# A change to a kernel

A Trainium2 kernel in raw Bass. Each change is traced through the code before it is run; then its result is given, and at the end why.

## The inputs

From the reference program:

~~~python
kernel_name = 'mk_seq_postln_d2_jaxref_r8_0b02cb'
~~~

The reference program's inputs, by name, type and shape:

~~~text
L0_attn_x: float32 [32, 256, 128]
L0_attn_W_in: float32 [256, 128]
L0_attn_conv_w: float32 [128, 4]
L0_attn_conv_b: float32 [128]
L0_attn_W_dt: float32 [128, 128]
L0_attn_b_dt: float32 [128]
L0_attn_A_log: float32 [128, 16]
L0_attn_Bp: float32 [128, 16]
L0_attn_Cp: float32 [128, 16]
L0_attn_Dp: float32 [128]
L0_attn_W_out: float32 [128, 128]
L0_ffn_w1_w: float32 [512, 128]
L0_ffn_w1_s: float32 [512]
L0_ffn_w2_w: float32 [512, 128]
L0_ffn_w2_s: float32 [512]
L0_ffn_h1_w: float32 [512, 512]
L0_ffn_h1_s: float32 [512]
L0_ffn_h2_w: float32 [512, 512]
L0_ffn_h2_s: float32 [512]
L0_ffn_w3_w: float32 [128, 512]
L0_ffn_w3_s: float32 [128]
L1_attn_Wq: float32 [128, 1024]
L1_attn_Wk: float32 [128, 1024]
L1_attn_Wv: float32 [128, 1024]
L1_attn_W_pre_th: float32 [16, 16]
L1_attn_W_post_th: float32 [16, 16]
L1_attn_mem_k: float32 [16, 4, 64]
L1_attn_mem_v: float32 [16, 4, 64]
L1_attn_head_scale_params: float32 [1, 16, 1, 1]
L1_attn_Wg: float32 [128, 1024]
L1_attn_bg: float32 [1024]
L1_attn_Wo: float32 [1024, 128]
L1_ffn_w1_w: float32 [512, 128]
L1_ffn_w1_s: float32 [512]
L1_ffn_w2_w: float32 [512, 128]
L1_ffn_w2_s: float32 [512]
L1_ffn_h1_w: float32 [512, 512]
L1_ffn_h1_s: float32 [512]
L1_ffn_h2_w: float32 [512, 512]
L1_ffn_h2_s: float32 [512]
L1_ffn_w3_w: float32 [128, 512]
L1_ffn_w3_s: float32 [128]
~~~

## The kernel

This version passes the check below. Parts that the changes do not touch are left out, as marked.

~~~python
from contextlib import ExitStack
import numpy as np
import concourse.bass as bass
from concourse import mybir
F32 = mybir.dt.float32
ALU = mybir.AluOpType
ACT = mybir.ActivationFunctionType
AXIS = mybir.AxisListType
P = 128
SEQS, SEQ = 32, 256
STATES, TAPS = 16, 4
HID = 512
HC = HID // P
HEADS, DH, MEM, TOPK = 16, 64, 4, 64
INNER = HEADS * DH
IC = INNER // P
KEYS = MEM + SEQ
QG = P // HEADS
GROUPS = SEQ // QG
QUADS = GROUPS // 4
# ... lines 21 to 27 stand in the diff
def seen_by(group):
    return MEM + QG * (group + 1)
class Room:
    def __init__(self, nc, ctx):
        self.nc, self.ctx = nc, ctx
    def sem(self, name):
        return self.ctx.enter_context(self.nc.semaphore(name))
    def sems(self, name, n):
        return [self.sem(f"{name}{i}") for i in range(n)]
    def sb(self, name, shape):
        return self.ctx.enter_context(self.nc.sbuf_tensor(name, shape, F32))
    def sbs(self, name, shape, n):
        return [self.sb(f"{name}{i}", shape) for i in range(n)]
class Root:
    STEPS = 4
# ... lines 43 to 45 left out
        self.stepped = sems.sem(name + "_stepped")
    def act_guess(self, act, k, v, y, t):
        act.activation(t, v, ACT.Ln).then_inc(self.logged, 1)
        act.wait_ge(self.logged, k + 1)
        act.activation(y, t, ACT.Exp, scale=-0.5).then_inc(self.guessed, 1)
    def pool_step(self, pool, k, v, y, t):
        pool.wait_ge(self.guessed, k + 1)
        pool.tensor_tensor(t, y, y, ALU.mult).then_inc(self.stepped, 1)
        pool.wait_ge(self.stepped, 4 * k + 1)
        pool.tensor_tensor(t, t, v, ALU.mult).then_inc(self.stepped, 1)
        pool.wait_ge(self.stepped, 4 * k + 2)
        pool.tensor_scalar(t, t, -0.5, 1.5, ALU.mult, ALU.add).then_inc(self.stepped, 1)
        pool.wait_ge(self.stepped, 4 * k + 3)
        pool.tensor_tensor(y, y, t, ALU.mult).then_inc(self.stepped, 1)
class Norm:
    def __init__(self, room, sems, name, meanmat, ident, after=None):
        self.cen, self.sq = room.sb(name + "_cen", [P, SEQ]), room.sb(name + "_sq", [P, SEQ])
        self.var, self.rs, self.t = (room.sb(f"{name}_{n}", [P, 2]) for n in ("var", "rs", "t"))
        self.meanmat, self.ident = meanmat, ident
        self.base = 0
# ... lines 66 to 116 left out
    def __init__(self, room, sems, name, banks, after=None):
        self.name = name
        self.banks = banks
        self.base = 0
# ... lines 121 to 175 left out
    def pe_hidden(self, pe, layer, m, src, made, ready=None):
# ... lines 177 to 184 left out
    def pe_h1(self, pe, k, m):
        k += self.base
        self.pe_hidden(pe, "h1", m, self.a, self.h1_made, (self.gated, 2 * k) if m == 0 else None)
    def act_h1(self, act, k, half):
        k += self.base
        act.wait_ge(self.h1_made, 2 * k + half + 1)
        o = self.banks["h1"][half]
        for m in range(2):
            mm = 2 * half + m
            last = act.activation(self.b[:, mm, :], o[:, m * SEQ:(m + 1) * SEQ], ACT.Gelu, scale=self.scale(2, mm))
        last.then_inc(self.h1_kept, 1)
    def pe_h2(self, pe, k, m):
        k += self.base
        self.pe_hidden(pe, "h2", m, self.b, self.h2_made, (self.h1_kept, 2 * k) if m == 0 else None)
    def act_h2(self, act, k, half):
        k += self.base
        act.wait_ge(self.h2_made, 2 * k + half + 1)
        o = self.banks["h2"][half]
        for m in range(2):
            mm = 2 * half + m
            last = act.activation(self.a[:, mm, :], o[:, m * SEQ:(m + 1) * SEQ], ACT.Gelu, scale=self.scale(3, mm))
        last.then_inc(self.h2_kept, 1)
# ... lines 207 to 219 left out
class Shared:
    def __init__(self, nc, ctx, d):
        room = self.room = Room(nc, ctx)
        self.d = d
        self.bank = [ctx.enter_context(nc.psum_tensor(f"bank{i}", [P, 512], F32)) for i in range(8)]
        self.x_mid = nc.dram_tensor("x_mid", [P, SEQS * SEQ], F32).ap()
        self.weights0_in, self.weights1_in = room.sem("weights0_in"), room.sem("weights1_in")
        self.ident, self.meanmat = room.sb("w_ident", [P, P]), room.sb("w_meanmat", [P, P])
# ... lines 228 to 236 left out
        self.f1 = Ffn(room, room, "f1", {k: bank[6:8] for k in ("w1", "w2", "h1", "h2", "w3")}, self.f0)
# ... lines 238 to 247 left out
def mixer_phase(nc, sh, ctx):
    d, bank, ident = sh.d, sh.bank, sh.ident
    sems, room = sh.room, Room(nc, ctx)
# ... lines 251 to 285 left out
    PERIODS = SEQS + 4
    def seq(b):
        return 0 <= b < SEQS
# ... lines 289 to 549 left out
def attention_phase(nc, sh, ctx, out):
    d, bank, ident = sh.d, sh.bank, sh.ident
    sems, room = sh.room, Room(nc, ctx)
    f1 = sh.f1
    f1.hidden(room)
    SLOT, PERIODS, KM = 8, SEQS + 2, HEADS * MEM
    BEATS = QUADS * SLOT
# ... lines 557 to 559 left out
    ROW = [sum(width(k) for k in range(g)) for g in range(GROUPS + 1)]
    ROW[GROUPS - 2:GROUPS] = ROW[GROUPS - 2] + KEYS, ROW[GROUPS - 2]
    T8 = room.sbs("T8_", [P, ROW[GROUPS]], 2)
    def pair_scores(b, g):
        at = min(ROW[g], ROW[g + 1])
        return T8[b % 2][:, at:at + min(2 * width(g), 512)]
    def scores(b, g, a=0, z=None):
        z = seen_by(g) if z is None else z
        return T8[b % 2][:, ROW[g] + a:ROW[g] + z]
    QUAD = [(30 - 2 * i, 31 - 2 * i, 2 * i, 2 * i + 1) for i in range(QUADS)]
# ... lines 570 to 582 stand in the diff
    v_tails = nc.dram_tensor("v_tails", [P, INNER], F32).ap()
    N1 = SEQ - (HALF - 1) * QG
    AT0, AT1 = room.sb("AT0", [P, HEADS, SEQ]), room.sb("AT1", [P, HEADS, N1])
# ... lines 586 to 593 stand in the diff
    peak, total, share = (room.sbs(n, [P, 4], 2) for n in ("peak", "total", "share"))
    r2, r3, x_c = room.sb("r2", [P, SEQ]), room.sb("r3", [P, SEQ]), room.sb("x_c", [P, SEQ])
    x_d = room.sbs("x_d", [P, SEQ], 2)
    hh = room.sb("hh", [P, 2 * IC])
    mkv = room.sb("mkv", [KM, 4])
    nc_ = Norm(room, sems, "nc", sh.meanmat, ident, sh.na)
    nd = Norm(room, sems, "nd", sh.meanmat, ident, sh.nb)
# ... lines 601 to 603 left out
    regrouped = [sems.sems(f"regrouped{blk}_", 4) for blk in range(2)]
    zeroed, pre_ready, mk_stage, memk_ready, wo_ready = (sems.sem(n) for n in
                                                         ("zeroed", "pre_ready", "mk_stage", "memk_ready", "wo_ready"))
    mk_root, q_root, k_root = Root(sems, "mk"), Root(sems, "q"), Root(sems, "k")
# ... lines 608 to 632 stand in the diff
        for b in range(2):
            sp.wait_ge(sh.mid_out[b], 16 * (SEQS // 2))
# ... lines 635 to 641 left out
        def regroup(b, blk):
            sp.wait_ge(s_kept, S_ALL * b + S_BEFORE[blk] + len(S_PIECES[blk]))
# ... lines 644 to 674 left out
    def tensor(pe):
# ... lines 676 to 688 left out
        def q_piece(b, c2):
            x = xb[b % NXB]
            o = FRONT[c2 % 2]
            if c2 >= 2:
                pe.wait_ge(q_kept, IC // 2 * b + c2 - 1)
            for c in range(2):
                at = (2 * c2 + c) * P
                last = pe.matmul(o[:, c * SEQ:(c + 1) * SEQ], sh.wq[:, at:at + P], x[:, MEM:], start=True, stop=True)
            last.then_inc(q_made, 1)
        def q_sum(b, c2):
# ... lines 699 to 706 left out
        def q_turn(b):
            pe.wait_ge(qn_made, b + 1)
            for t in range(2):
                last = pe.transpose(Q_TURN[:, t * HEADS:(t + 1) * HEADS], qn[:, t * P:(t + 1) * P], ident[0:HEADS, 0:HEADS])
            last.then_inc(q_turned, 1)
        def k_piece(b, t, f):
            x = xb[b % NXB]
            if t == 0 and f == 0:
                pe.wait_ge(x_loaded[b % NXB], 16 * (b // NXB + 1))
# ... lines 716 to 722 stand in the diff
            pe.wait_ge(k_scaled, 4 * b + 2 * t + c4 + 1)
            if t or c4:
# ... lines 725 to 747 stand in the diff
            if k % 2 == 0:
                pe.wait_ge(regrouped[blk][k // 2], 64 * (b + 1))
            if n:
                pe.wait_ge(t_kept, n)
            pe.matmul(MIX[:, 0:pair.shape[-1]], pre[:], pair, start=True, stop=True).then_inc(premixed, 1)
        def mix_back(b, i, j):
# ... lines 754 to 761 left out
            if g >= HALF:
                m = min(width(g), 2 * P) - P
                last = pe.matmul(at1[0:m, j * P:(j + 1) * P], scores(b, g, P, P + m), posts[j][:], start=True, stop=True)
            if g in (HALF - 1, GROUPS - 1):
                c = P if g == HALF - 1 else 2 * P
# ... lines 767 to 773 stand in the diff
                pe.wait_ge(v_kept, len(WV) * (b + 1))
# ... lines 775 to 787 stand in the diff
                if c in (0, IC - 2):
                    pe.wait_ge(ctx_gated, IC // 2 * b + (3 if c == 0 else 4))
                last = pe.matmul(BACK[0][:, 0:SEQ], sh.wo[:, c, :], gate[:, c, :], start=c == 0, stop=c == IC - 1)
# ... lines 791 to 797 left out
        def g_piece(b, c2):
            o = FRONT[c2 % 2]
            if c2 < 2 and seq(b + 1):
                pe.wait_ge(q_kept, IC // 2 * (b + 1) + c2 + 3)
            if c2 >= 2:
                pe.wait_ge(g_kept, IC // 2 * b + c2 - 1)
            for c in range(2):
                at = (2 * c2 + c) * P
                last = pe.matmul(o[:, c * SEQ:(c + 1) * SEQ], sh.wg[:, at:at + P], xb[b % NXB][:, MEM:], start=True, stop=True)
            last.then_inc(g_made, 1)
# ... lines 808 to 877 stand in the diff
                    for k in range(PAIRS):
                        if PREMIX_BEAT[blk][k] == t and seq(f):
                            premix(f, blk, k)
    def scalar(act):
# ... lines 882 to 885 left out
        act.activation(sq[0][0:KM, 0:DH], sh.mk[:, 0:DH], ACT.Square).then_inc(mk_stage, 1)
        act.wait_ge(mk_stage, 3)
        mk_root.act_guess(act, 0, mkv[:, 1:2], mkv[:, 3:4], mkv[:, 2:3])
        act.wait_ge(tail_stage, 1)
        act.activation(V_tail[:, 0:512], bank[1][:], ACT.Copy)
# ... lines 891 to 912 stand in the diff
                           K_TURN[:].rearrange("p (c t) -> p c t", c=4), ACT.Copy).then_inc(k_kept, 1)
# ... lines 914 to 927 stand in the diff
        def q_guess(b):
            act.wait_ge(q_clipped, b + 1)
            q_root.act_guess(act, b, q_sq[:], rq[:], q_t[:])
        def s_keep(b, blk, piece):
            n = S_BEFORE[blk] + piece
            act.wait_ge(s_made, S_ALL * b + n + 1)
            if n == 0:
                act.wait_ge(q_root.stepped, Root.STEPS * (b + 1))
# ... lines 936 to 945 left out
        def t_keep(b, blk, k):
            pair = pair_scores(b, PREMIX[blk][2 * k])
            act.wait_ge(premixed, 2 * PAIRS * b + PAIRS * blk + k + 1)
            act.activation(pair, MIX[:, 0:pair.shape[-1]], ACT.Copy).then_inc(t_kept, 1)
        def at_keep(b, i):
# ... lines 951 to 956 left out
            q0, two = big * QG, 2 * QG
# ... lines 958 to 964 left out
            if i == QUADS - 1:
                act.activation(AT1[0:MEM, :, 0:QG], turn(at1[0:MEM, 2 * P:3 * P]), ACT.Copy).then_inc(at_kept, 1)
        def v_keep(b, n):
            t, f = WV[n]
            act.wait_ge(v_made, len(WV) * b + n + 1)
            act.activation(V[:, t, f * 512:(f + 1) * 512], BACK[n % 2][:], ACT.Copy).then_inc(v_kept, 1)
        def g_keep(b, c2):
            act.wait_ge(g_made, IC // 2 * b + c2 + 1)
            for c in range(2):
                cc = 2 * c2 + c
                last = act.activation(gate[:, cc, :], FRONT[c2 % 2][:, c * SEQ:(c + 1) * SEQ], ACT.Tanh,
                                      bias=hh[:, IC + cc:IC + cc + 1], scale=0.5)
            last.then_inc(g_kept, 1)
# ... lines 978 to 1054 stand in the diff
                            t_keep(f, blk, k)
    def vector(dve):
        for s in sh.mixed_end:
# ... lines 1058 to 1060 left out
        dve.tensor_reduce(mkv[:, 0:1], sq[0][0:KM, 0:DH], AXIS.X, ALU.add).then_inc(mk_stage, 1)
        dve.wait_ge(mk_stage, 2)
        dve.tensor_scalar(mkv[:, 1:2], mkv[:, 0:1], NORM_EPS ** 2, None, ALU.max).then_inc(mk_stage, 1)
        dve.wait_ge(mk_root.stepped, Root.STEPS)
        dve.tensor_scalar(sq[1][0:KM, 0:P], sh.mk[:], mkv[:, 3:4], None, ALU.mult).then_inc(mk_stage, 1)
        dve.wait_ge(mk_stage, 5)
        for half in range(2):
            rows = slice(half * DH, (half + 1) * DH)
            src = bank[0][rows, 0:KM].rearrange("p (c two m) -> p c two m", two=2, m=MEM)[:, :, half, :]
            dve.tensor_copy(kT[rows, :, 0:MEM], src).then_inc(memk_ready, 1)
        dve.tensor_scalar(hh[:], sh.hv[:], 0.5, None, ALU.mult).then_inc(mk_stage, 1)
        dve.wait_ge(mk_stage, 6)
        for c in range(IC):
            last = dve.tensor_scalar(sh.wo[:, c, :], sh.wo[:, c, :], hh[:, c:c + 1], None, ALU.mult)
        last.then_inc(wo_ready, 1)
        dve.wait_ge(mixes_in, 16 * 2 * QG)
# ... lines 1077 to 1083 stand in the diff
            dve.reciprocal(share[k % 2][:], total[k % 2][:]).then_inc(shared, 1)
        def cut(b, i, j, turned_at):
            nonlocal count
            k, g = QUADS * b + i, QUAD[i][j]
# ... lines 1088 to 1124 stand in the diff
            k = QUADS * b + i
            for j, g in enumerate(QUAD[i]):
                if j % 2 == 0:
                    dve.wait_ge(masked, HALF * b + PAIR_AT[g] + 1)
                dve.max(top[k % 2][:, j, :], scores(b, g)).then_inc(ranked, 1)
                firsts[j] = count = count + 1
# ... lines 1131 to 1138 stand in the diff
                pair = [cut(b, i, j, at[j]) for j in (j0, j0 + 1)]
                while pair:
                    left = []
                    for one in pair:
                        if next(one, "ended") != "ended":
# ... lines 1144 to 1168 stand in the diff
                dve.wait_ge(g_kept, IC // 2 * (b + 1))
            view = gate[:, 2 * c2:2 * c2 + 2, :].rearrange("p c t -> p (c t)")
            dve.scalar_tensor_tensor(out=view, in0=view, scalar=1.0, in1=BACK[c2 % 2][:], op0=ALU.add,
                                     op1=ALU.mult).then_inc(ctx_gated, 1)
        for p in range(PERIODS):
            f, r, a = p, p - 1, p - 2
            for t in range(BEATS):
                slot, u = divmod(t, SLOT)
                if seq(r):
                    if u == 0:
                        ranking, steps, done = rank(r, slot), rank_steps(slot), 0
                    while done < steps * (u + 1) // SLOT:
                        next(ranking)
# ... lines 1182 to 1223 stand in the diff
        for b in range(2):
# ... lines 1225 to 1231 stand in the diff
        last.then_inc(zeroed, 1)
        mk_root.pool_step(pool, 0, mkv[:, 1:2], mkv[:, 3:4], mkv[:, 2:3])
        pool.wait_ge(mixes_in, 16 * 2 * QG)
        def share_posts(k):
            pool.wait_ge(shared, k + 1)
            if k:
# ... lines 1238 to 1248 stand in the diff
            at = ROW[g] + seen_by(g) - QG
            apart = ROW[g + 1] + seen_by(g + 1) - QG - at
            for one in range(2):
                at1 = at + one * apart
                last = pool.tensor_tensor(T8[b % 2][:, at1:at1 + QG], T8[b % 2][:, at1:at1 + QG], sh.mask[:], ALU.add)
            last.then_inc(masked, 1)
# ... lines 1255 to 1278 stand in the diff
                        if PREMIX_BEAT[blk][k] == t and seq(f):
                            hide(f, blk, k)
# ... lines 1281 to 1342 left out
~~~

## The check

Each version is built for the chip and then run in the instruction-level simulator with its race detector on. The run must end, and the outputs must be finite and agree with the reference within bounds. A version can fail by a data race, a semaphore race, a deadlock, NaN or inf, wrong values, a read of memory that it has not written, or a refusal by the build. The simulator fills memory that was never written with NaN and refuses most reads of bytes that still belong to an earlier tile.

## Change 1, to the kernel above

~~~diff
--- before.py
+++ after.py
@@ -21,7 +21,8 @@
 QK_SCALE = 10.0
 LN_EPS = 1e-5
 NORM_EPS = 1e-12
-MASKED = float(np.finfo(np.float32).min)
+LOWEST = float(np.finfo(np.float32).min)
+MASKED, CUT = LOWEST / 2, LOWEST * 0.45
 HALF = GROUPS // 2
 W_LO, W_HI = MEM + P, KEYS
 EXP_LN, SILU, GELU = "natural_log_exp_and_others", "silu_and_others", "gelu_and_others"
@@ -570,13 +571,13 @@
     PREMIX = [list(range(HALF)), [g for i in range(QUADS) for g in (30 - 2 * i, 31 - 2 * i)]]
     PAIR_AT = {g: (blk * HALF + k) // 2 for blk in range(2) for k, g in enumerate(PREMIX[blk])}
     SN = room.sb("SN", [P, HEADS, KEYS])
-    qz = room.sb("qz", [P, HEADS, SEQ])
+    qT = room.sb("qT", [P, IC, SEQ])
     kT = room.sb("kT", [P, IC, KEYS])
-    ktok = room.sb("ktok", [P, INNER])
+    ktok = room.sbs("ktok", [P, INNER], 2)
     sq = room.sbs("sq", [P, 512], 2)
     qn = room.sb("qn", [HEADS, SEQ])
     q_sq, q_t, rq = (room.sb(n, [P, 2 * HEADS]) for n in ("q_sq", "q_t", "rq"))
-    k_sq, k_t, rk = (room.sb(n, [P, HEADS]) for n in ("k_sq", "k_t", "rk"))
+    k_sq, k_t, rk = (room.sbs(n, [P, HEADS], 2) for n in ("k_sq", "k_t", "rk"))
     V, V2 = room.sb("V", [P, 2, INNER]), room.sb("V2", [MEM, INNER])
     gate = room.sb("gate", [P, IC, SEQ])
     x_tail, V_tail = gate[:, 0, 0:SEQS * MEM], SN[:].rearrange("p h t -> p (h t)")[:, 0:INNER]
@@ -586,8 +587,8 @@
     AT2 = room.sb("AT2", [MEM, HEADS, QG])
     NXB = 3
     xb = room.sbs("xb", [P, MEM + SEQ], NXB)
-    E = room.sbs("E", [P, KEYS], 4)
-    W = room.sbs("W", [P, KEYS], 2)
+    off = room.sbs("off", [P, KEYS], 4)
+    W = room.sbs("W", [P, KEYS], 4)
     neg = room.sbs("neg", [P, P], 2)
     posts = room.sbs("posts", [P, P], 4)
     top = room.sbs("top", [P, 4, 8], 2)
@@ -608,25 +609,58 @@
     q_made, q_squared, q_kept, q_summed = (sems.sem(n) for n in ("q_made", "q_squared", "q_kept", "q_summed"))
     qn_made, q_turned, q_clipped = (sems.sem(n) for n in ("qn_made", "q_turned", "q_clipped"))
     k_made, k_squared, k_reduced, k_clipped = (sems.sem(n) for n in ("k_made", "k_squared", "k_reduced", "k_clipped"))
+    k_raw, k_folded = sems.sem("k_raw"), sems.sem("k_folded")
     k_scaled, k_turned, k_kept = (sems.sem(n) for n in ("k_scaled", "k_turned", "k_kept"))
     s_made, s_kept = sems.sem("s_made"), sems.sem("s_kept")
     premixed, t_kept, masked = sems.sem("premixed"), sems.sem("t_kept"), sems.sem("masked")
     ranked, peaked, turned, e_made, shared = (sems.sem(n) for n in ("ranked", "peaked", "turned", "e_made", "shared"))
+    limited, off_made, cut_made = sems.sems("limited", 4), sems.sem("off_made"), sems.sem("cut_made")
     posts_made, back_mixed, at_kept = sems.sem("posts_made"), sems.sem("back_mixed"), sems.sem("at_kept")
     v_made, v_kept, g_made, g_kept = (sems.sem(n) for n in ("v_made", "v_kept", "g_made", "g_kept"))
     attended, ctx_gated, wo_made, r2_made = (sems.sem(n) for n in ("attended", "ctx_gated", "wo_made", "r2_made"))
     KEPT = [sum(3 + (k in (0, QUADS - 1)) for k in range(i)) for i in range(QUADS + 1)]
     AT_KEEPS = KEPT[QUADS]
-    S_PIECES = [[range(h, min(h + 3, HEADS)) for h in range(0, HEADS, 3)], [range(h, h + 1) for h in range(HEADS)]]
+    S_PIECES = [[range(h + half, min(h + 6, HEADS), 2) for h in range(0, HEADS, 6) for half in range(2)],
+                [range(h, h + 1) for h in range(HEADS)]]
     S_BEFORE = (0, len(S_PIECES[0]))
     S_ALL = len(S_PIECES[0]) + len(S_PIECES[1])
-    PREMIX_BEAT = [list(range(35, 51, 2)), [51, 53, 54, 56, 57, 59, 60, 62]]
+    PREMIX_BEAT = [list(range(36, 52, 2)), [51, 53, 54, 56, 57, 59, 60, 62]]
     PAIRS = HALF // 2
     FRONT, MIX, ATB, BACK = bank[0:3], bank[3], bank[4:6], bank[6:8]
     K_TURN, Q_SUMS, Q_TURN = FRONT[2], FRONT[2], FRONT[2]
     WV = [(t, f) for t in range(2) for f in range(2)]
     TURNED = [g for g in range(GROUPS) if seen_by(g) > TOPK and seen_by(g) - TOPK + 1 < TOPK]
     WHOLE = [g for g in range(GROUPS) if seen_by(g) <= TOPK]
+    CUTS = [[i for i in range(QUADS) if QUAD[i][j] not in WHOLE] for j in range(4)]
+    def limit(g):
+        below = seen_by(g) - TOPK + 1
+        return (True, below) if below < TOPK else (False, TOPK)
+    def rank_steps(i, wide_only=False):
+        n = 5
+        for g in QUAD[i][:2] if wide_only else QUAD[i]:
+            if g not in WHOLE:
+                turn, nth = limit(g)
+                n += turn + 2 * ((nth - 1) // 8)
+        return n
+    def cuts_before(b, i, j):
+        order = [QUAD[x][y] for x in range(QUADS) for y in range(4) if QUAD[x][y] not in WHOLE]
+        return b * len(order) + order.index(QUAD[i][j])
+    WIDE_CUT = [-(-rank_steps(i, True) * SLOT // rank_steps(i)) for i in range(QUADS)]
+    WIDE_EXP = [u + 1 for u in WIDE_CUT]
+    NARROW_CUT, NARROW_EXP, SHARE = SLOT, SLOT + 2, SLOT + 4
+    MIX_BACK = [[SLOT * i + SLOT + 5 + j // (2 if i == QUADS - 1 else 1) for j in range(4)] for i in range(QUADS)]
+    AT_KEEP = [beats[-1] + 1 for beats in MIX_BACK]
+    ATTEND, GATE, WO, R2 = (8, 10, 11, 13), (9, 11, 12, 14), 15, 16
+    Q, Q_SUM, Q_KEPT, QT, Q_CLIP, Q_ROOT = (15, 16, 18, 20), (17, 18, 20, 21), 22, 23, 24, 27
+    MEAN1, CEN1, VAR1, LIFT1, SPREAD1, END1 = 17, 18, 19, 20, 22, 24
+    GATES, S_SET, X_SET = (22, 22, 24, 25), 22, 26
+    W1, W2, GATED, H1, H1_KEPT, H2, H2_KEPT = 24, 26, (27, 28), 29, (31, 33), 36, (38, 40)
+    W3, R3, MEAN2, CEN2, VAR2, LIFT2, SPREAD2, END2 = 42, 45, 46, 47, 48, 49, 51, 53
+    V_BEATS = (52, 54, 57, 60)
+    S0, S1 = (28, 30, 32), 41
+    def whose(p, t, beat):
+        b = p - 1 - (beat // BEATS)
+        return b if beat % BEATS == t and 0 <= b < SEQS else None
     def seq(b):
         return 0 <= b < SEQS
     def sync(sp):
@@ -716,7 +750,7 @@
                 if b:
                     pe.wait_ge(s_kept, S_ALL * b)
             if t:
-                pe.wait_ge(k_scaled, 4 * b + f + 1)
+                pe.wait_ge(k_raw, 4 * b + f + 1)
             pe.matmul(FRONT[f][:], x[:, MEM + t * P:MEM + (t + 1) * P], sh.wk[:, f * 512:(f + 1) * 512],
                       start=True, stop=True).then_inc(k_made, 1)
         def k_turn(b, t, c4):
@@ -725,23 +759,25 @@
                 pe.wait_ge(k_kept, 4 * b + 2 * t + c4)
             for c in range(4):
                 at = (4 * c4 + c) * P
-                last = pe.transpose(K_TURN[:, c * P:(c + 1) * P], ktok[:, at:at + P], ident[:])
+                last = pe.transpose(K_TURN[:, c * P:(c + 1) * P], ktok[t][:, at:at + P], ident[:])
             last.then_inc(k_turned, 1)
         def score(b, blk, piece):
             n = S_BEFORE[blk] + piece
-            o = FRONT[n % 3]
             if n == 0:
                 pe.wait_ge(q_clipped, b + 1)
                 pe.wait_ge(q_kept, IC // 2 * (b + 1))
                 if b:
                     pe.wait_ge(g_kept, IC // 2 * b)
-            if n >= 3:
-                pe.wait_ge(s_kept, S_ALL * b + n - 2)
+            if n >= 2:
+                pe.wait_ge(s_kept, S_ALL * b + n - 1)
             w = W_LO if blk == 0 else W_HI
-            for j, h in enumerate(S_PIECES[blk][piece]):
-                last = pe.matmul(o[:, j * w:(j + 1) * w], qz[:, h, blk * P:(blk + 1) * P], kT[:, h // 2, 0:w],
-                                 start=True, stop=True)
-            last.then_inc(s_made, 1)
+            for j, even in enumerate(S_PIECES[blk][piece]):
+                for half in range(2):
+                    rows = slice(half * DH, (half + 1) * DH)
+                    last = pe.matmul(FRONT[(n + half) % 3][:, j * w:(j + 1) * w], qT[rows, even // 2, blk * P:(blk + 1) * P],
+                                     kT[rows, even // 2, 0:w], start=True, stop=True)
+                    if j == len(S_PIECES[blk][piece]) - 1:
+                        last.then_inc(s_made, 1)
         def premix(b, blk, k):
             pair = pair_scores(b, PREMIX[blk][2 * k])
             n = 2 * PAIRS * b + PAIRS * blk + k
@@ -767,7 +803,7 @@
                 last = pe.matmul(at1[0:MEM, 2 * P:3 * P], scores(b, g, c, c + MEM), posts[j][:], start=True, stop=True)
             last.then_inc(back_mixed, 1)
         def attend(b, c2):
-            o = BACK[c2 % 2]
+            o, cols = BACK[c2 % 2], lambda h: slice(h * DH, (h + 1) * DH)
             if c2 == 0:
                 pe.wait_ge(at_kept, AT_KEEPS * (b + 1))
                 pe.wait_ge(memv_in, 32 * (b + 1))
@@ -775,13 +811,13 @@
             if c2 >= 2:
                 pe.wait_ge(ctx_gated, IC // 2 * b + c2 - 1)
             for c in range(2):
-                for half in range(2):
-                    h = 2 * (2 * c2 + c) + half
-                    out_ = o[half * DH:(half + 1) * DH, c * SEQ:(c + 1) * SEQ]
-                    cols = slice(h * DH, (h + 1) * DH)
-                    pe.matmul(out_, V[:, 0, cols], AT0[:, h, :], start=True, stop=False)
-                    pe.matmul(out_[:, SEQ - N1:SEQ], V[:, 1, cols], AT1[:, h, :], start=False, stop=False)
-                    last = pe.matmul(out_[:, SEQ - QG:SEQ], V2[:, cols], AT2[:, h, :], start=False, stop=True)
+                tiles = [(o[half * DH:(half + 1) * DH, c * SEQ:(c + 1) * SEQ], 2 * (2 * c2 + c) + half) for half in range(2)]
+                for out_, h in tiles:
+                    pe.matmul(out_, V[:, 0, cols(h)], AT0[:, h, :], start=True, stop=False)
+                for out_, h in tiles:
+                    pe.matmul(out_[:, SEQ - N1:SEQ], V[:, 1, cols(h)], AT1[:, h, :], start=False, stop=False)
+                for out_, h in tiles:
+                    last = pe.matmul(out_[:, SEQ - QG:SEQ], V2[:, cols(h)], AT2[:, h, :], start=False, stop=True)
             last.then_inc(attended, 1)
         def project_out(b):
             for c in range(IC):
@@ -808,70 +844,66 @@
         for p in range(PERIODS):
             f, r, a = p, p - 1, p - 2
             for t in range(BEATS):
-                slot, u = divmod(t, SLOT)
                 if t in (0, 1) and seq(f):
                     k_piece(f, 0, t)
-                if t in (2, 3) and seq(a):
-                    mix_back(a, QUADS - 1, 2 * (t - 2))
-                    mix_back(a, QUADS - 1, 2 * (t - 2) + 1)
-                if 12 <= t < 16 and seq(r):
-                    mix_back(r, 0, t - 12)
-                if slot >= 2 and 2 <= u < 6 and seq(r):
-                    mix_back(r, slot - 1, u - 2)
+                if t in ATTEND and seq(a):
+                    attend(a, ATTEND.index(t))
+                for i in range(QUADS):
+                    for j in range(4):
+                        if (b := whose(p, t, MIX_BACK[i][j])) is not None:
+                            mix_back(b, i, j)
                 if t in (7, 8) and seq(f):
                     k_turn(f, 0, t - 7)
-                    k_piece(f, 1, t - 7)
-                if t in (6, 8, 10, 11) and seq(a):
-                    attend(a, (6, 8, 10, 11).index(t))
-                if t in (14, 15) and seq(f):
-                    k_turn(f, 1, t - 14)
-                if t == 13 and seq(a):
+                if t in (2, 3) and seq(f):
+                    k_piece(f, 1, t - 2)
+                if t in (12, 13) and seq(f):
+                    k_turn(f, 1, t - 12)
+                if t == WO and seq(a):
                     project_out(a)
-                if t in (15, 16, 18, 20) and seq(f):
-                    q_piece(f, (15, 16, 18, 20).index(t))
-                if t in (17, 18, 20, 21) and seq(f):
-                    q_sum(f, (17, 18, 20, 21).index(t))
-                if t == 16 and seq(a):
+                if t in Q and seq(f):
+                    q_piece(f, Q.index(t))
+                if t in Q_SUM and seq(f):
+                    q_sum(f, Q_SUM.index(t))
+                if t == MEAN1 and seq(a):
                     pe.wait_ge(r2_made, a + 1)
                     nc_.pe_mean(pe, BACK[1], r2[:])
-                if t == 18 and seq(a):
+                if t == VAR1 and seq(a):
                     nc_.pe_var(pe, a, BACK[1])
-                if t == 21 and seq(a):
+                if t == SPREAD1 and seq(a):
                     nc_.pe_spread(pe, a, BACK[1])
-                if t in (22, 24, 25) and seq(r):
-                    for c2 in ((0, 1) if t == 22 else (t - 22,)):
+                for c2 in range(IC // 2):
+                    if t == GATES[c2] and seq(r):
                         g_piece(r, c2)
-                if t == 23 and seq(a):
+                if t == QT and seq(f):
+                    q_turn(f)
+                if t == W1 and seq(a):
                     pe.wait_ge(nc_.normed, nc_.base + a + 1)
                     f1.pe_w1(pe, 0, x_c[:])
                     f1.pe_w1(pe, 1, x_c[:])
-                if t == 24 and seq(f):
-                    q_turn(f)
-                if t == 25 and seq(a):
+                if t == W2 and seq(a):
                     for half in range(2):
                         pe.wait_ge(f1.silu_made, 2 * (f1.base + a) + half + 1)
                         f1.pe_w2(pe, half, x_c[:])
-                if 28 <= t < 32 and seq(a):
-                    f1.pe_h1(pe, a, t - 28)
-                if 27 <= t < 33 and seq(f):
-                    score(f, 0, t - 27)
-                if 35 <= t < 39 and seq(a):
-                    f1.pe_h2(pe, a, t - 35)
-                if t == 41 and seq(a):
+                if H1 <= t < H1 + HC and seq(a):
+                    f1.pe_h1(pe, a, t - H1)
+                if t in S0 and seq(f):
+                    score(f, 0, 2 * S0.index(t))
+                if H2 <= t < H2 + HC and seq(a):
+                    f1.pe_h2(pe, a, t - H2)
+                if t == W3 and seq(a):
                     f1.pe_w3(pe, a)
-                if 40 <= t < 48 and seq(f):
-                    score(f, 1, 2 * (t - 40))
-                    score(f, 1, 2 * (t - 40) + 1)
-                if t == 43 and seq(a):
+                if S1 <= t < S1 + 8 and seq(f):
+                    score(f, 1, 2 * (t - S1))
+                if t == MEAN2 and seq(a):
                     pe.wait_ge(f1.added, f1.base + a + 1)
                     nd.pe_mean(pe, BACK[1], r3[:])
-                if t == 45 and seq(a):
+                if t == VAR2 and seq(a):
                     nd.pe_var(pe, a, BACK[1])
-                if t == 48 and seq(a):
+                if t == SPREAD2 and seq(a):
                     nd.pe_spread(pe, a, BACK[1])
-                if t in (50, 52, 55, 58) and seq(r):
-                    n = (50, 52, 55, 58).index(t)
-                    if n == 0 and seq(a):
+                if t in V_BEATS and seq(r):
+                    n = V_BEATS.index(t)
+                    if n == 1 and seq(a):
                         pe.wait_ge(nd.normed, nd.base + a + 1)
                     v_piece(r, n)
                 for blk in range(2):
@@ -891,22 +923,27 @@
         act.activation(V_tail[:, 512:], bank[2][:], ACT.Copy).then_inc(tail_stage, 1)
         act.wait_ge(zeroed, 2)
         act.wait_ge(wo_ready, 1)
-        def exps(b, i):
+        def exps(b, i, pair):
             k = QUADS * b + i
             act.wait_ge(peaked, k + 1)
-            for j, g in enumerate(QUAD[i]):
-                n = seen_by(g)
-                if g in WHOLE:
-                    act.activation(scores(b, g), scores(b, g), ACT.Exp, bias=peak[k % 2][:, j:j + 1],
-                                   accum_out=total[k % 2][:, j:j + 1]).then_inc(e_made, 1)
-                else:
-                    act.activation(E[j][:, 0:n], scores(b, g), ACT.Exp, bias=peak[k % 2][:, j:j + 1]).then_inc(e_made, 1)
+            for j in (2 * pair, 2 * pair + 1):
+                g = QUAD[i][j]
+                if g not in WHOLE:
+                    act.wait_ge(cut_made, cuts_before(b, i, j) + 1)
+                act.activation(scores(b, g), scores(b, g), ACT.Exp, bias=peak[k % 2][:, j:j + 1],
+                               accum_out=total[k % 2][:, j:j + 1]).then_inc(e_made, 1)
         def k_square(b, t, f):
-            act.wait_ge(k_made, 4 * b + 2 * t + f + 1)
+            n = 4 * b + 2 * t + f
+            act.wait_ge(k_made, n + 1)
+            if n >= 2:
+                act.wait_ge(k_reduced, n - 1)
             act.activation(sq[f][:], FRONT[f][:], ACT.Square).then_inc(k_squared, 1)
+            if t == 0 and b:
+                act.wait_ge(k_turned, 4 * b)
+            act.activation(ktok[t][:, f * 512:(f + 1) * 512], FRONT[f][:], ACT.Copy).then_inc(k_raw, 1)
         def k_guess(b, t):
             act.wait_ge(k_clipped, 2 * b + t + 1)
-            k_root.act_guess(act, 2 * b + t, k_sq[:], rk[:], k_t[:])
+            k_root.act_guess(act, 2 * b + t, k_sq[t][:], rk[t][:], k_t[t][:])
         def k_keep(b, t, c4):
             act.wait_ge(k_turned, 4 * b + 2 * t + c4 + 1)
             act.activation(kT[:, 4 * c4:4 * c4 + 4, MEM + t * P:MEM + (t + 1) * P],
@@ -914,14 +951,12 @@
         def q_keep(b, c2):
             o = FRONT[c2 % 2]
             act.wait_ge(q_made, IC // 2 * b + c2 + 1)
+            if c2 == 0:
+                act.wait_ge(k_reduced, 4 * (b + 1))
             if c2 >= 2:
                 act.wait_ge(q_summed, IC // 2 * b + c2 - 1)
             act.activation(sq[c2 % 2][:], o[:], ACT.Square).then_inc(q_squared, 1)
-            for half in range(2):
-                rows = slice(half * DH, (half + 1) * DH)
-                dst = qz[rows, 4 * c2:4 * c2 + 4, :].rearrange("p (c two) t -> p c two t", two=2)[:, :, half, :]
-                last = act.activation(dst, o[rows, :].rearrange("p (c t) -> p c t", c=2), ACT.Copy)
-            last.then_inc(q_kept, 1)
+            act.activation(qT[:, 2 * c2:2 * c2 + 2, :], o[:].rearrange("p (c t) -> p c t", c=2), ACT.Copy).then_inc(q_kept, 1)
         def qn_keep(b):
             act.wait_ge(q_summed, IC // 2 * (b + 1))
             act.activation(qn[:], Q_SUMS[0:HEADS, 0:SEQ], ACT.Copy).then_inc(qn_made, 1)
@@ -978,77 +1013,65 @@
         for p in range(PERIODS):
             f, r, a = p, p - 1, p - 2
             for t in range(BEATS):
-                slot, u = divmod(t, SLOT)
-                if t in (0, 1) and seq(f):
-                    k_square(f, 0, t)
-                if u == 1 and slot not in (3, 4) and seq(r):
-                    if slot == 5:
-                        act.preload_act_table_set(EXP_LN)
-                    exps(r, slot)
-                if t == 3 and seq(f):
-                    k_guess(f, 0)
-                if t == 4 and seq(a):
-                    at_keep(a, QUADS - 1)
+                if t < 4 and seq(f):
+                    k_square(f, t // 2, t % 2)
+                for i in range(QUADS):
+                    if (b := whose(p, t, SLOT * i + WIDE_EXP[i])) is not None:
+                        exps(b, i, 0)
+                    if (b := whose(p, t, SLOT * i + NARROW_EXP)) is not None:
+                        exps(b, i, 1)
+                    if (b := whose(p, t, AT_KEEP[i])) is not None:
+                        at_keep(b, i)
+                if t in (5, 9) and seq(f):
+                    k_guess(f, t // 9)
                 if t in (7, 8) and seq(f):
                     k_keep(f, 0, t - 7)
-                    k_square(f, 1, t - 7)
-                if t == 10 and seq(f):
-                    k_guess(f, 1)
-                if t in (14, 15) and seq(f):
-                    k_keep(f, 1, t - 14)
-                if t in (15, 16, 18, 20) and seq(f):
-                    q_keep(f, (15, 16, 18, 20).index(t))
-                if t == 16 and seq(r):
-                    at_keep(r, 0)
-                if slot >= 2 and u == 6 and seq(r):
-                    at_keep(r, slot - 1)
-                if t == 18 and seq(a):
+                if t in (12, 13) and seq(f):
+                    k_keep(f, 1, t - 12)
+                if t in Q and seq(f):
+                    q_keep(f, Q.index(t))
+                if t == CEN1 and seq(a):
                     nc_.act_square(act, a)
-                if t == 20 and seq(a):
+                if t == LIFT1 and seq(a):
                     nc_.act_root(act, a)
-                if t == 22 and seq(f):
+                if t == Q_KEPT and seq(f):
                     qn_keep(f)
-                if t == 22:
+                if t == S_SET:
                     act.preload_act_table_set(SILU)
-                    if seq(r):
-                        g_keep(r, 0)
-                        g_keep(r, 1)
-                if t == 23 and seq(a):
+                for c2 in range(IC // 2):
+                    if t == GATES[c2] and seq(r):
+                        g_keep(r, c2)
+                if t == W1 and seq(a):
                     f1.act_silu(act, a, 0)
                     f1.act_silu(act, a, 1)
-                if t in (24, 25) and seq(r):
-                    g_keep(r, t - 22)
-                if t == 26:
+                if t == X_SET:
                     act.preload_act_table_set(EXP_LN)
-                    if seq(f):
-                        q_guess(f)
-                    if seq(r):
-                        exps(r, 3)
-                if t == 30 and seq(a):
-                    act.preload_act_table_set(GELU)
-                    f1.act_h1(act, a, 0)
-                if t == 32 and seq(a):
-                    f1.act_h1(act, a, 1)
-                if t == 34:
-                    act.preload_act_table_set(EXP_LN)
-                    if seq(r):
-                        exps(r, 4)
-                if 27 <= t < 33 and seq(f):
-                    s_keep(f, 0, t - 27)
-                if t == 37 and seq(a):
-                    act.preload_act_table_set(GELU)
-                    f1.act_h2(act, a, 0)
-                if t == 39 and seq(a):
-                    f1.act_h2(act, a, 1)
-                if 40 <= t < 48 and seq(f):
-                    s_keep(f, 1, 2 * (t - 40))
-                    s_keep(f, 1, 2 * (t - 40) + 1)
-                if t == 44 and seq(a):
+                if t == Q_ROOT and seq(f):
+                    q_guess(f)
+                if t in S0 and seq(f):
+                    s_keep(f, 0, 2 * S0.index(t))
+                    s_keep(f, 0, 2 * S0.index(t) + 1)
+                if t in H1_KEPT and seq(a):
+                    if t == H1_KEPT[0]:
+                        act.preload_act_table_set(GELU)
+                    f1.act_h1(act, a, H1_KEPT.index(t))
+                    if t == H1_KEPT[1]:
+                        act.preload_act_table_set(EXP_LN)
+                if t in H2_KEPT and seq(a):
+                    if t == H2_KEPT[0]:
+                        act.preload_act_table_set(GELU)
+                    f1.act_h2(act, a, H2_KEPT.index(t))
+                    if t == H2_KEPT[1]:
+                        act.preload_act_table_set(EXP_LN)
+                if S1 <= t < S1 + 8 and seq(f):
+                    s_keep(f, 1, 2 * (t - S1))
+                    s_keep(f, 1, 2 * (t - S1) + 1)
+                if t == CEN2 and seq(a):
                     nd.act_square(act, a)
-                if t == 47 and seq(a):
+                if t == LIFT2 and seq(a):
                     nd.act_root(act, a)
-                if t in (50, 52, 55, 58) and seq(r):
-                    v_keep(r, (50, 52, 55, 58).index(t))
+                if t in V_BEATS and seq(r):
+                    v_keep(r, V_BEATS.index(t))
                 for blk in range(2):
                     for k in range(PAIRS):
                         if PREMIX_BEAT[blk][k] == t and seq(f):
@@ -1077,7 +1100,6 @@
         dve.tensor_scalar(pre[:], pre[:], QK_SCALE, None, ALU.mult).then_inc(pre_ready, 1)
         count = 0
         def share_out(k):
-            dve.wait_ge(ranked, count)
             dve.wait_ge(e_made, 4 * (k + 1))
             if k >= 2:
                 dve.wait_ge(posts_made, 4 * (k - 1))
@@ -1088,37 +1110,27 @@
             n, s, best = seen_by(g), scores(b, g), top[k % 2][:, j, :]
             if g in WHOLE:
                 return
-            below = n - TOPK + 1
-            turn = below < TOPK
-            nth = below if turn else TOPK
-            base, work = s, W[j % 2][:, 0:n]
-            found = firsts[j]
+            turn, nth = limit(g)
+            base, work = s, W[j][:, 0:n]
+            found, rounds = firsts[j], (nth - 1) // 8
             if turn:
                 base = neg[g % 2][:, 0:n]
                 dve.wait_ge(turned, turned_at)
                 dve.wait_ge(peaked, k + 1)
-                dve.max(best, base).then_inc(ranked, 1)
-                found = count = count + 1
+                dve.max(best, base).then_inc(ranked if rounds else limited[j], 1)
+                found = count = count + (1 if rounds else 0)
                 yield
             src = base
-            for _ in range((nth - 1) // 8):
+            for done in range(1, rounds + 1):
                 dve.wait_ge(ranked, found)
-                dve.match_replace(work, best, src, MASKED).then_inc(ranked, 1)
+                dve.match_replace(work, best, src, LOWEST).then_inc(ranked, 1)
                 removed = count = count + 1
                 yield
                 dve.wait_ge(ranked, removed)
-                dve.max(best, work).then_inc(ranked, 1)
-                found = count = count + 1
+                dve.max(best, work).then_inc(ranked if done < rounds else limited[j], 1)
+                found = count = count + (1 if done < rounds else 0)
                 src = work
                 yield
-            at = (nth - 1) % 8
-            dve.wait_ge(e_made, 4 * k + j + 1)
-            dve.wait_ge(ranked, found)
-            dve.scalar_tensor_tensor(out=s, in0=base, scalar=best[:, at:at + 1], in1=E[j][:, 0:n],
-                                     op0=ALU.is_le if turn else ALU.is_ge, op1=ALU.mult,
-                                     accum_out=total[k % 2][:, j:j + 1]).then_inc(ranked, 1)
-            count += 1
-            yield
         firsts = [0] * 4
         def rank(b, i):
             nonlocal count
@@ -1131,8 +1143,6 @@
                 yield
             dve.wait_ge(ranked, count)
             dve.tensor_scalar(peak[k % 2][:], top[k % 2][:, :, 0], -1.0, None, ALU.mult).then_inc(peaked, 1)
-            if k:
-                share_out(k - 1)
             yield
             for j0 in (0, 2):
                 at = [len(TURNED) * b + 1 + (TURNED.index(g) if g in TURNED else 0) for g in QUAD[i]]
@@ -1144,25 +1154,6 @@
                             left.append(one)
                             yield
                     pair = left
-        def rank_steps(i):
-            n = 5
-            for g in QUAD[i]:
-                if g not in WHOLE:
-                    below = seen_by(g) - TOPK + 1
-                    n += (2 + 2 * ((below - 1) // 8)) if below < TOPK else (1 + 2 * ((TOPK - 1) // 8))
-            return n
-        def k_reduce(b, t, f):
-            dve.wait_ge(k_squared, 4 * b + 2 * t + f + 1)
-            dve.tensor_reduce(k_sq[:, f * 8:(f + 1) * 8], sq[f][:].rearrange("p (h d) -> p h d", d=DH), AXIS.X,
-                              ALU.add).then_inc(k_reduced, 1)
-        def k_scale(b, t, f):
-            if f == 0:
-                dve.wait_ge(k_root.stepped, Root.STEPS * (2 * b + t + 1))
-                if b or t:
-                    dve.wait_ge(k_turned, 4 * b + 2 * t)
-            by_head = lambda x: x.rearrange("p (h d) -> p h d", d=DH)
-            dve.tensor_tensor(by_head(ktok[:, f * 512:(f + 1) * 512]), by_head(FRONT[f][:]),
-                              rk[:, f * 8:(f + 1) * 8].unsqueeze(2).to_broadcast([P, 8, DH]), ALU.mult).then_inc(k_scaled, 1)
         def gate_ctx(b, c2):
             dve.wait_ge(attended, IC // 2 * b + c2 + 1)
             if c2 == 0:
@@ -1182,42 +1173,35 @@
                         done += 1
                     if u == SLOT - 1 and next(ranking, "ended") != "ended":
                         raise AssertionError("a ranking longer than counted")
-                if t in (1, 2) and seq(f):
-                    k_reduce(f, 0, t - 1)
-                if t in (5, 6) and seq(f):
-                    k_scale(f, 0, t - 5)
-                if t in (8, 9) and seq(f):
-                    k_reduce(f, 1, t - 8)
-                if t in (12, 13) and seq(f):
-                    k_scale(f, 1, t - 12)
-                if t in (7, 9, 11, 12) and seq(a):
-                    gate_ctx(a, (7, 9, 11, 12).index(t))
-                if t == 15 and seq(a):
+                for i in range(QUADS):
+                    if (b := whose(p, t, SLOT * i + SHARE)) is not None:
+                        share_out(QUADS * b + i)
+                if t in GATE and seq(a):
+                    gate_ctx(a, GATE.index(t))
+                if t == R2 and seq(a):
                     dve.wait_ge(wo_made, a + 1)
                     dve.tensor_tensor(r2[:], BACK[0][:, 0:SEQ], xb[a % NXB][:, MEM:], ALU.add).then_inc(r2_made, 1)
-                if t == 17 and seq(a):
+                if t == CEN1 and seq(a):
                     nc_.dve_centre(dve, a, BACK[1], r2[:])
-                if t == 19 and seq(a):
+                if t == LIFT1 and seq(a):
                     nc_.dve_lift(dve, a, BACK[1])
-                if t == 22 and seq(a):
+                if t == END1 and seq(a):
                     nc_.dve_finish(dve, a, BACK[1], x_c[:])
-                if t == 25 and seq(f):
+                if t == Q_CLIP and seq(f):
                     dve.wait_ge(q_turned, f + 1)
                     dve.tensor_scalar(q_sq[:], Q_TURN[:, 0:2 * HEADS], NORM_EPS ** 2, None, ALU.max).then_inc(q_clipped, 1)
-                if t in (26, 27) and seq(a):
-                    f1.dve_gate(dve, a, t - 26)
-                if t == 42 and seq(a):
+                if t in GATED and seq(a):
+                    f1.dve_gate(dve, a, GATED.index(t))
+                if t == R3 and seq(a):
                     f1.dve_add(dve, a, x_c[:], r3[:])
-                if t == 44 and seq(a):
+                if t == CEN2 and seq(a):
                     nd.dve_centre(dve, a, BACK[1], r3[:])
-                if t == 46 and seq(a):
+                if t == LIFT2 and seq(a):
                     nd.dve_lift(dve, a, BACK[1])
-                if t == 49 and seq(a):
+                if t == END2 and seq(a):
                     if a >= 2:
                         dve.wait_ge(y_out[a % 2], 16 * (a // 2))
                     nd.dve_finish(dve, a, BACK[1], x_d[a % 2][:])
-            if r == SEQS - 1:
-                share_out(QUADS * SEQS - 1)
     def gpsimd(pool):
         for s in sh.mixed_end:
             pool.wait_ge(s, 1)
@@ -1225,7 +1209,7 @@
             pool.wait_ge(sh.mid_out[b], 16 * (SEQS // 2))
         pool.memset(pre[:], 0.0)
         pool.memset(post[:], 0.0).then_inc(zeroed, 1)
-        for x in (*T8, AT0, AT1, AT2, qz):
+        for x in (*T8, AT0, AT1, AT2):
             pool.memset(x[:], 0.0) if x in T8 else pool.memset(x[:].rearrange("p h t -> p (h t)"), 0.0)
         for x in xb:
             last = pool.memset(x[:, 0:MEM], 0.0)
@@ -1238,11 +1222,44 @@
                 pool.wait_ge(back_mixed, 4 * k)
             for j in range(4):
                 pool.tensor_scalar(posts[j][:], post[:], share[k % 2][:, j:j + 1], 1.0, ALU.mult, ALU.mult).then_inc(posts_made, 1)
-        def turn(b, i):
+        def cut_off(b, i, pair):
+            for j in (2 * pair, 2 * pair + 1):
+                g = QUAD[i][j]
+                if g in WHOLE:
+                    continue
+                turn, nth = limit(g)
+                n, at = seen_by(g), (nth - 1) % 8
+                base = neg[g % 2][:, 0:n] if turn else scores(b, g)
+                least = top[i % 2][:, j, at:at + 1]
+                pool.wait_ge(limited[j], len(CUTS[j]) * b + CUTS[j].index(i) + 1)
+                pool.tensor_scalar(off[j][:, 0:n], base, least, CUT, ALU.is_gt if turn else ALU.is_lt, ALU.mult).then_inc(off_made, 1)
+                pool.wait_ge(off_made, cuts_before(b, i, j) + 1)
+                pool.tensor_tensor(scores(b, g), scores(b, g), off[j][:, 0:n], ALU.add).then_inc(cut_made, 1)
+        def turn_over(b, i):
             for g in QUAD[i][2:]:
                 if g in TURNED:
                     pool.wait_ge(masked, HALF * b + PAIR_AT[g] + 1)
                     pool.tensor_scalar(neg[g % 2][:, 0:seen_by(g)], scores(b, g), -1.0, 1.0, ALU.mult, ALU.mult).then_inc(turned, 1)
+        FOLDS = 6
+        def k_reduce(b, t, f):
+            n = 4 * b + 2 * t + f
+            pool.wait_ge(k_squared, n + 1)
+            s = sq[f][:].rearrange("p (h d) -> p h d", d=DH)
+            for k in range(FOLDS):
+                w = DH >> (k + 1)
+                if k:
+                    pool.wait_ge(k_folded, (FOLDS - 1) * n + k)
+                if k < FOLDS - 1:
+                    pool.tensor_tensor(s[:, :, 0:w], s[:, :, 0:w], s[:, :, w:2 * w], ALU.add).then_inc(k_folded, 1)
+                else:
+                    pool.tensor_tensor(k_sq[t][:, f * 8:(f + 1) * 8].unsqueeze(2), s[:, :, 0:1], s[:, :, 1:2], ALU.add).then_inc(k_reduced, 1)
+        def k_scale(b, t, f):
+            pool.wait_ge(k_raw, 4 * b + 2 * t + f + 1)
+            if f == 0:
+                pool.wait_ge(k_root.stepped, Root.STEPS * (2 * b + t + 1))
+            by_head = ktok[t][:, f * 512:(f + 1) * 512].rearrange("p (h d) -> p h d", d=DH)
+            pool.tensor_tensor(by_head, by_head, rk[t][:, f * 8:(f + 1) * 8].unsqueeze(2).to_broadcast([P, 8, DH]),
+                               ALU.mult).then_inc(k_scaled, 1)
         def hide(b, blk, k):
             g = PREMIX[blk][2 * k]
             pool.wait_ge(t_kept, 2 * PAIRS * b + PAIRS * blk + k + 1)
@@ -1255,24 +1272,31 @@
         for p in range(PERIODS):
             f, r, a = p, p - 1, p - 2
             for t in range(BEATS):
-                slot, u = divmod(t, SLOT)
-                if u == 1:
-                    if slot == 0 and seq(a):
-                        share_posts(QUADS * a + QUADS - 1)
-                    if slot and seq(r):
-                        share_posts(QUADS * r + slot - 1)
-                    if seq(r):
-                        turn(r, slot)
-                if t in (2, 9) and seq(f):
-                    pool.wait_ge(k_reduced, 4 * f + 2 * (t // 9) + 2)
-                    pool.tensor_scalar(k_sq[:], k_sq[:], NORM_EPS ** 2, 1.0, ALU.max, ALU.mult).then_inc(k_clipped, 1)
-                if t in (4, 11) and seq(f):
-                    k_root.pool_step(pool, 2 * f + t // 11, k_sq[:], rk[:], k_t[:])
-                if t == 20 and seq(a):
+                for i in range(QUADS):
+                    if (b := whose(p, t, SLOT * i + 1)) is not None:
+                        turn_over(b, i)
+                    if (b := whose(p, t, SLOT * i + WIDE_CUT[i])) is not None:
+                        cut_off(b, i, 0)
+                    if (b := whose(p, t, SLOT * i + NARROW_CUT)) is not None:
+                        cut_off(b, i, 1)
+                    if (b := whose(p, t, SLOT * i + SHARE)) is not None:
+                        share_posts(QUADS * b + i)
+                if t in (1, 3) and seq(f):
+                    for half in range(2):
+                        k_reduce(f, t // 3, half)
+                    n = 2 * f + t // 3
+                    pool.wait_ge(k_reduced, 2 * n + 2)
+                    pool.tensor_scalar(k_sq[t // 3][:], k_sq[t // 3][:], NORM_EPS ** 2, 1.0, ALU.max, ALU.mult).then_inc(k_clipped, 1)
+                if t in (5, 9) and seq(f):
+                    one = t // 9
+                    k_root.pool_step(pool, 2 * f + one, k_sq[one][:], rk[one][:], k_t[one][:])
+                    k_scale(f, one, 0)
+                    k_scale(f, one, 1)
+                if t == LIFT1 and seq(a):
                     nc_.pool_root(pool, a)
-                if t == 26 and seq(f):
+                if t == Q_ROOT and seq(f):
                     q_root.pool_step(pool, f, q_sq[:], rq[:], q_t[:])
-                if t == 47 and seq(a):
+                if t == LIFT2 and seq(a):
                     nd.pool_root(pool, a)
                 for blk in range(2):
                     for k in range(PAIRS):
~~~

### Trace

1. Hunks, in order.
   - Constants: `LOWEST`, `MASKED = LOWEST / 2`, `CUT`.
   - Buffers: `qz` becomes `qT`. `ktok`, `k_sq`, `k_t` and `rk` are doubled. `E` becomes `off`, and `W` goes to 4.
   - Semaphores: `k_raw`, `k_folded`, `limited[4]`, `off_made`, `cut_made`. `S_PIECES` is regrouped and a beat table is added.
   - PE: `k_piece` wait, `k_turn`, split `score`, reordered `attend`, new beats.
   - Act: `exps` by pair, `k_square` with a raw copy, `q_keep` into `qT`, new beats.
   - DVE: `cut` ends at `limited`. `share_out` moves, and `k_reduce` and `k_scale` leave.
   - Pool: no `qz` memset; adds `cut_off`, `k_reduce`, `k_scale`; `turn` is renamed `turn_over`.

2. Numbers: QG=8, GROUPS=32, QUADS=8, `seen_by(g)`=12+8g. WHOLE is g 0..6, TURNED is g 7..14. Wide groups take 14 steps each, so wide-only is 33. Totals by i are 33,33,33,34,41,49,57,62. `WIDE_CUT` is 8,8,8,8,7,6,5,5. DVE has done `steps*(u+1)//8` by beat u, so step 33 falls at u=WIDE_CUT-1, before Pool's beat. `cut` yields `turn + 2*rounds`, equal to the count.

3. Values. Is the cut the old comparison? The old code kept s>=thr; now `is_lt` times CUT is added. Turned: it kept -s<=thr; now `is_gt` cuts. Masked plus cut is 0.95 of LOWEST, which is finite, and its exp is 0. Replacement uses LOWEST, below MASKED. The building of `sh.mask` is left out; no printed line still uses MASKED, so nothing printed contradicts it.

4. Semaphore counts. `limited[0]` gets one increment per quad: wait 8b+i+1. `CUTS[3]` is i=3..7 and `CUTS[2]` is i=4..7, matching `QUAD[i][3]`=2i+1 and `QUAD[i][2]`=2i. For g=7, rounds=0, so the negated max itself raises `limited[3]` and `count` is unchanged. `cuts_before` runs by i then j. Pool issues (i,0) at 8i+WIDE_CUT, (i,1) at 8i+8 and (i+1,0) at 8i+13 or later: same order. `e_made` order is likewise 8i+WIDE_EXP, 8i+10, then at least 8i+14.

5. Does DVE overwrite `top[k%2]` while Pool reads `least`? The next writer is rank k+2. `share_out(k)` at 8i+12, inside slot k+1, does `dve.wait_ge(e_made, 4 * (k + 1))`. Those exps waited on `cut_made`, which follows the read of `top`. The same wait covers `peak`. `total[k%2]` is rewritten by exps k+2, behind `peaked` k+3, issued after `share_out(k)`. Pool's `top[i % 2]` equals k%2 because QUADS is even.

6. Scores in place: Pool adds `off` after `limited[j]`. DVE's earlier read in `match_replace` was itself waited through `ranked` before the final max. `off_made` separates Pool's two instructions. `neg` is rewritten at 8(i+1)+1, after `cut_off` at 8i+8 on Pool, where `pool.wait_ge(off_made, cuts_before(b, i, j) + 1)` follows the read of `neg`. PE reads scores after `posts_made`, from `shared`, from `e_made`.

7. `W[j]` is rewritten one slot later by DVE. Its last reader signals only `limited`. Before the new `match_replace`, DVE waits on `ranked` increments from instructions issued after that reader. DVE is a strict FIFO, and the hazard is write-after-read only. Closed.

8. K path, n=4b+2t+f. `k_piece` with t=1 waits `k_raw` 4b+f+1, after both Act reads of FRONT[f]. `sq[f]` reuse has `k_reduced` n-1, which is fold n-2. Folds: w=32,16,8,4,2 raise `k_folded` (5 per n) and w=1 raises `k_reduced`; waits 5n+k fit. `ktok` reuse waits `k_turned` 4b after Square, before Copy. Pool scaling waits `k_raw` and `stepped`. The [P,8,1] operands match.

9. The removed DVE reads of FRONT took a PE guard with them: who protects `q_piece(b,0)` on FRONT[0]? PE's `k_turn(1,·)` waits `k_scaled` 4b+4, and Pool there waited `k_raw` 4b+4. `q_keep` waits `k_reduced` 4(b+1) before `sq`. The next `k_square` follows Act's `q_summed` wait in `qn_keep`.

10. `score`. Blk 0 pieces are 0,2,4 / 1,3,5 / 6,8,10 / 7,9,11 / 12,14 / 13,15; widest 3×132=396 columns. At n=2 the halves use banks 2 and 0; `s_kept` n-1=1 frees bank 0, and `q_clipped` freed bank 2. At n=6: banks 0 and 1, pieces 3 and 4, and the wait of 5 covers both. The Trainium skill's PSUM page forbids different row tiles in one bank at once; the halves always differ in bank, and reuse passes through Act. Rows 64:128 match on both operands. `qT` needs no zeros because each half contracts 64 rows. The body of `s_keep` is partly left out; its head loop cannot be seen.

11. `attend` interleaves two accumulation groups in one bank. Does the second start erase the first? Outputs are partitions 0:64 and 64:128. The Trainium skill's PSUM page gives the clear as bank × written quadrants, so they are disjoint. c=1 starts after c=0 has ended.

12. Back banks: project at 15 waits `ctx_gated` 3 and 4; gates are at 9,11,12,14. `v_piece` 0 at 52 uses BACK[0], whose `dve_add` reader is covered by the `f1.added` wait at 46. Piece 1 at 54 uses BACK[1] and waits `nd.normed` from beat 53.

13. Deadlock by beats. Pool 8i+8, Act 8i+10, DVE and Pool 8i+12, PE 8i+13.., Act 8i+17. For i=7: PE 69,69,70,70, Act 71 (t=7), attend t=8. K: Act 0..3, Pool 1 and 3, root 5 and 9, turns 7,8,12,13. Act at t=2 needs `k_reduced` from Pool t=1. The last share is beat 68, p=33, inside PERIODS=34. No backward wait appears.

14. Act tables: exps at t=25, 26, 33 and 40 fall between SILU or GELU preloads. The ScalarE page says the back end places a load before an activation that needs one, so the cost is time only.

15. Space: qT -8192, ktok +4096, W +2080, small tiles +192: it shrinks. Semaphores rise by 8; the total cannot be formed.

16. Forecast: no fault reached. The riskiest access is Pool's new read of `top` against DVE's rewrite two slots later, closed by `dve.wait_ge(e_made, 4 * (k + 1))`. What remains is in unseen lines (`s_keep`, mask building). A pass is expected.

Verdict before the run: it passes the check (chance of passing: 77 in 100).

### Result

The version passed the check.

## Why change 1 passed

A near version deadlocked:

~~~text
DeadlockException: Deadlock detected!
simulate(): machine quiescent with 22 timeline(s) still parked — deadlock:
  core 0 I-10270: parked on SemWait { wait: SyncWait { sync_type: semaphore, id: 231, ant_name: Some("posts_made"), wait_mode: sem_ge_imm, wait_value: Some(13), wait_reg: None }, receive_overhead_ns: 12 }
  core 0 I-22481: parked on SemWait { wait: SyncWait { sync_type: semaphore, id: 230, ant_name: Some("cut_made"), wait_mode: sem_ge_imm, wait_value: Some(7), wait_reg: None }, receive_overhead_ns: 8 }
[cut]
~~~

From that version to this one (the hunks that bear on the fault; one other is left out):

~~~diff
--- before.py
+++ after.py
@@ -648,6 +648,7 @@
     WIDE_CUT = [-(-rank_steps(i, True) * SLOT // rank_steps(i)) for i in range(QUADS)]
     WIDE_EXP = [u + 1 for u in WIDE_CUT]
-    NARROW_CUT, NARROW_EXP, SHARE, MIX_BACK, AT_KEEP = SLOT, SLOT + 2, SLOT + 4, SLOT + 5, SLOT + 9
-    LAST_MIX, LAST_KEEP = (5, 6), 7
+    NARROW_CUT, NARROW_EXP, SHARE = SLOT, SLOT + 2, SLOT + 4
+    MIX_BACK = [[SLOT * i + SLOT + 5 + j // (2 if i == QUADS - 1 else 1) for j in range(4)] for i in range(QUADS)]
+    AT_KEEP = [beats[-1] + 1 for beats in MIX_BACK]
     ATTEND, GATE, WO, R2 = (8, 10, 11, 13), (9, 11, 12, 14), 15, 16
     Q, Q_SUM, Q_KEPT, QT, Q_CLIP, Q_ROOT = (15, 16, 18, 20), (17, 18, 20, 21), 22, 23, 24, 27
@@ -658,4 +659,7 @@
     V_BEATS = (52, 54, 57, 60)
     S0, S1 = (28, 30, 32), 41
+    def whose(p, t, beat):
+        b = p - 1 - (beat // BEATS)
+        return b if beat % BEATS == t and 0 <= b < SEQS else None
     def seq(b):
         return 0 <= b < SEQS
@@ -845,10 +849,8 @@
                 if t in ATTEND and seq(a):
                     attend(a, ATTEND.index(t))
-                if t in LAST_MIX and seq(a):
-                    mix_back(a, QUADS - 1, 2 * LAST_MIX.index(t))
-                    mix_back(a, QUADS - 1, 2 * LAST_MIX.index(t) + 1)
-                for i in range(QUADS - 1):
-                    if 0 <= t - SLOT * i - MIX_BACK < 4 and seq(r):
-                        mix_back(r, i, t - SLOT * i - MIX_BACK)
+                for i in range(QUADS):
+                    for j in range(4):
+                        if (b := whose(p, t, MIX_BACK[i][j])) is not None:
+                            mix_back(b, i, j)
                 if t in (7, 8) and seq(f):
                     k_turn(f, 0, t - 7)
@@ -1014,17 +1016,13 @@
                 if t < 4 and seq(f):
                     k_square(f, t // 2, t % 2)
-                if t == NARROW_EXP - SLOT and seq(a):
-                    exps(a, QUADS - 1, 1)
                 for i in range(QUADS):
-                    if t == SLOT * i + WIDE_EXP[i] and seq(r):
-                        exps(r, i, 0)
-                    if t == SLOT * i + NARROW_EXP and seq(r):
-                        exps(r, i, 1)
-                    if t == SLOT * i + AT_KEEP and seq(r):
-                        at_keep(r, i)
+                    if (b := whose(p, t, SLOT * i + WIDE_EXP[i])) is not None:
+                        exps(b, i, 0)
+                    if (b := whose(p, t, SLOT * i + NARROW_EXP)) is not None:
+                        exps(b, i, 1)
+                    if (b := whose(p, t, AT_KEEP[i])) is not None:
+                        at_keep(b, i)
                 if t in (5, 9) and seq(f):
                     k_guess(f, t // 9)
-                if t == LAST_KEEP and seq(a):
-                    at_keep(a, QUADS - 1)
                 if t in (7, 8) and seq(f):
                     k_keep(f, 0, t - 7)
@@ -1277,17 +1273,13 @@
             f, r, a = p, p - 1, p - 2
             for t in range(BEATS):
-                if t == NARROW_CUT - SLOT and seq(a):
-                    cut_off(a, QUADS - 1, 1)
                 for i in range(QUADS):
-                    if t == SLOT * i + NARROW_CUT and seq(r):
-                        cut_off(r, i, 1)
-                    if t == SLOT * i + 1 and seq(r):
-                        turn_over(r, i)
-                    if t == SLOT * i + WIDE_CUT[i] and seq(r):
-                        cut_off(r, i, 0)
-                    if t == SLOT * i + SHARE and seq(r):
-                        share_posts(QUADS * r + i)
-                if t == SHARE - SLOT and seq(a):
-                    share_posts(QUADS * a + QUADS - 1)
+                    if (b := whose(p, t, SLOT * i + 1)) is not None:
+                        turn_over(b, i)
+                    if (b := whose(p, t, SLOT * i + WIDE_CUT[i])) is not None:
+                        cut_off(b, i, 0)
+                    if (b := whose(p, t, SLOT * i + NARROW_CUT)) is not None:
+                        cut_off(b, i, 1)
+                    if (b := whose(p, t, SLOT * i + SHARE)) is not None:
+                        share_posts(QUADS * b + i)
                 if t in (1, 3) and seq(f):
                     for half in range(2):
~~~

The tightest place is Pool's order of the cuts. `off_made` and `cut_made` are waited by `cuts_before`, so the cuts must be issued wide pair first. For quad 3, `rank_steps` is 34 against 33 for the wide pair, so `WIDE_CUT[3]` is ceil(264/34) = 8, equal to `NARROW_CUT`; both cuts fall on beat 32. The passing loop tests `WIDE_CUT[i]` before `NARROW_CUT`.

The near version tested the narrow one first. Quads 0 to 2 have only WHOLE narrow groups, so 6 cuts went through. In quad 3, group 7 has index 8: Pool raised `off_made` to 7, then waited for 9, and the wide cuts stood behind it on the same queue. The message fits. `cut_made` 7 is the wait in `exps(0, 3, 0)`, and `posts_made` 13 is likely `mix_back(0, 3, 0)`. Pool's own park is not in the printed part. The rule comes from the code: a count names a position in issue order.

The near version also lost work past beat 63: quad 6's `mix_back` with j=3 falls at 48+13+3 = 64 and its `at_keep` at 48+17 = 65, neither a beat under `seq(r)`. That is not run. `whose` carries such beats into the next period.

On a chip. No chip run of this version is shown, and a pass in the simulator leaves that open.

The trace in hindsight. The forecast was right. Step 4 decided the cut order and step 13 the beats past 63. Step 4 gave (i,0) at 8i+WIDE_CUT and (i,1) at 8i+8 and closed on the same order, although the `WIDE_CUT` figures of step 2 make these one beat for quads 0 to 3; only the order of the two tests inside the beat settles it, and that line was not quoted. The step 16 choice, the read of `top`, is sound but was not the tight spot. Steps 3 and 10 left the mask and `s_keep` open, in left-out lines; the pass settles them for the simulator. The table loads of step 14 rest on the page cited there.

To carry over. When two instruction groups share a counter waited by absolute position and their beats are computed, look for beats that coincide and read the order of the tests inside that beat. Also check that beats past the end of a period are still issued.
